# A change to a kernel

A Trainium2 kernel in raw Bass. Each change is traced through the code before it is run; then its result is given, and at the end why.

## The inputs

From the reference program:

~~~python
kernel_name = 'mk_recurrent_d1_jaxref_r8_84aeb4'
_drawn_inputs = setup_inputs
def setup_inputs(seed: int=0):
    np.random.seed(seed)
    _w = jnp.asarray
    def _L0_attn_setup():
        import jax, jax.numpy as jnp
        import numpy as np
        H = 512
        D = 1024
        N = 16
        K = 4
        R = 32
        BATCH = 1
        L = 256
        EPS = 1e-06
        def _rmsnorm(x, w):
            return x * jax.lax.rsqrt(jnp.mean(x * x, axis=-1, keepdims=True) + EPS) * w
        key = jax.random.key(seed)
        ks = jax.random.split(key, 10)
        s = 0.02
        return {'hidden_states': jax.random.normal(ks[0], (BATCH, L, H), jnp.float32), 'W_in': jax.random.normal(ks[1], (2 * D, H), jnp.float32) * s, 'conv_w': jax.random.normal(ks[2], (D, K), jnp.float32) * s, 'conv_b': jax.random.normal(ks[3], (D,), jnp.float32) * s, 'Wx': jax.random.normal(ks[4], (R + 2 * N, D), jnp.float32) * s, 'dt_ln_w': jnp.ones((R,), jnp.float32), 'b_ln_w': jnp.ones((N,), jnp.float32), 'c_ln_w': jnp.ones((N,), jnp.float32), 'Wdt': jax.random.normal(ks[5], (D, R), jnp.float32) * s, 'dt_bias': jax.random.normal(ks[6], (D,), jnp.float32) * s, 'A': -jnp.exp(jax.random.normal(ks[7], (D, N), jnp.float32) * 0.5), 'D_param': jnp.ones((D,), jnp.float32), 'W_out': jax.random.normal(ks[8], (H, D), jnp.float32) * s}
    _L0_attn_in = _L0_attn_setup()
    def _L0_ffn_setup():
        import jax, jax.numpy as jnp
        import numpy as np
        HIDDEN = 512
        INTER = 1376
        key = jax.random.key(seed)
        k0, k1, k2, k3 = jax.random.split(key, 4)
        scale_h = 1.0 / np.sqrt(HIDDEN)
        scale_i = 1.0 / np.sqrt(INTER)
        return {'x': jax.random.normal(k0, (4, 32, HIDDEN), dtype=jnp.float32), 'w_gate': jax.random.normal(k1, (INTER, HIDDEN), dtype=jnp.float32) * scale_h, 'w_up': jax.random.normal(k2, (INTER, HIDDEN), dtype=jnp.float32) * scale_h, 'w_down': jax.random.normal(k3, (HIDDEN, INTER), dtype=jnp.float32) * scale_i}
    _L0_ffn_in = _L0_ffn_setup()
    _d = {'L0_attn_hidden_states': _L0_attn_in['hidden_states'], 'L0_attn_W_in': _L0_attn_in['W_in'], 'L0_attn_conv_w': _L0_attn_in['conv_w'], 'L0_attn_conv_b': _L0_attn_in['conv_b'], 'L0_attn_Wx': _L0_attn_in['Wx'], 'L0_attn_dt_ln_w': _L0_attn_in['dt_ln_w'], 'L0_attn_b_ln_w': _L0_attn_in['b_ln_w'], 'L0_attn_c_ln_w': _L0_attn_in['c_ln_w'], 'L0_attn_Wdt': _L0_attn_in['Wdt'], 'L0_attn_dt_bias': _L0_attn_in['dt_bias'], 'L0_attn_A': _L0_attn_in['A'], 'L0_attn_D_param': _L0_attn_in['D_param'], 'L0_attn_W_out': _L0_attn_in['W_out'], 'L0_ffn_w_gate': _L0_ffn_in['w_gate'], 'L0_ffn_w_up': _L0_ffn_in['w_up'], 'L0_ffn_w_down': _L0_ffn_in['w_down']}
    _x0 = _d['L0_attn_hidden_states']
    _d['L0_attn_hidden_states'] = jax.random.normal(jax.random.fold_in(jax.random.key(seed), 1), (4, 512, 512), dtype=_x0.dtype)
    del _x0
    return _d
def setup_inputs(seed=0):
    import zlib
    import numpy as np
    out = dict(_drawn_inputs(seed))
    spreads = {'L0_attn_dt_ln_w': (1.0, 0.2),
     'L0_attn_b_ln_w': (1.0, 0.2),
     'L0_attn_c_ln_w': (1.0, 0.2),
     'L0_attn_D_param': (1.0, 0.2)}
    factors = {}
    for name, (base, spread) in spreads.items():
        noise = np.random.default_rng([zlib.crc32(name.encode()), seed]).standard_normal(out[name].shape)
        drawn = base * np.exp(spread * noise) if base else spread * noise
        out[name] = jnp.asarray(drawn.astype(out[name].dtype))
    for name, factor in factors.items():
        out[name] = (out[name] * factor).astype(out[name].dtype)
    return out
~~~

## The kernel

This version passes the check below. Parts that the changes do not touch are left out, as marked.

~~~python
import numpy as np
import concourse.bass as bass
from concourse import mybir
from concourse.alu_op_type import AluOpType as ALU
from contextlib import ExitStack
NB, T, H, D, N, R, KC, I = 4, 512, 512, 1024, 16, 32, 4, 1376
P = 128
KH, KD, KI, TC = H // P, D // P, -(-I // P), T // P
HF = 2
JH = KD // HF
UNITS = N * HF
SLOTS = 2 * UNITS
SCANS = UNITS * JH
PAIRS = KD // 2
F = R + 2 * N
G = R + 1
FN = F + 1
LN_EPS, RMS_EPS = 1e-5, 1e-6
Z_MAX = 88.0
W_RING, HI_RING, B_RING, U_RING, H_BANKS = 2, 2, 2, 3, 2
FFN0, GATE1, OUT0, U0, DOWN0, GATE0 = 0, 11, 13, 17, 21, 27
ENTRIES = 29
TAIL_DOWN, TAIL_OUT = 29, 35
FIRST = [U0, U0 + 1, U0 + 2, U0 + 3, GATE0, GATE0 + 1]
LAST = list(range(OUT0 + 4)) + 2 * [TAIL_DOWN + d for d in range(6)] + [TAIL_OUT + o for o in range(4)]
N_SPLIT = 19
S_FFN, S_GATE1, S_XT, S_OUT, S_U, S_DOWN, S_GATE0 = 0, 22, 26, 27, 35, 43, 55
S_YB1, S_Z1, S_OT, S_YB0, S_SSM, S_DTT, S_Z0 = 1, 5, 36, 40, 48, 54, 57
S_TAIL_DOWN, S_TAIL_OUT = (36, 44), 53
def split_order():
    jobs = [(FFN0 + t, S_FFN + 2 * t) for t in range(KI)]
    jobs += [(GATE1 + e, S_GATE1 + 2 * e) for e in range(2)]
    jobs += [(U0 + e, S_U + 2 * e) for e in range(4)]
    jobs += [(GATE0 + e, S_GATE0 + 2 * e) for e in range(2)]
    return [(o, k, s) for o, (k, s) in enumerate(jobs)]
SPLITS = split_order()
HI_AT = {s + 1: (o, k) for o, k, s in SPLITS}
LO_AT = {s + 2: (o, k) for o, k, s in SPLITS}
ORDINAL = {k: o for o, k, s in SPLITS}
def dbu_buffer(s):
    return s % U_RING if s < SLOTS - 1 else 1
def dbu_free(s):
    before = max(r for r in range(s - SLOTS, s) if dbu_buffer(r % SLOTS) == dbu_buffer(s))
    return 2 * (before + 1)
def load_order(first, last):
    acts = [(2 * i + 0.5, "row", i) for i in range(UNITS - B_RING)]
    if not last:
# ... lines 48 to 61 left out
    after = {}
# ... lines 63 to 70 left out
def build(nc, x, w_ring, w_x, w_dt, conv_w, conv_b, a_par, d_par, ln_w, ident_d, out):
    fp32 = mybir.dt.float32
    fp32r = mybir.dt.float32r
    ACT = mybir.ActivationFunctionType
    AX = mybir.AxisListType
    ctx = ExitStack()
    with ctx:
        def sb(name, shape, dtype=fp32):
            return ctx.enter_context(nc.sbuf_tensor("sb_" + name, shape, dtype))
        def ps(name):
            return ctx.enter_context(nc.psum_tensor(name, [P, T], fp32))
        def sem(name):
            return ctx.enter_context(nc.semaphore(name))
# ... lines 84 to 103 left out
        nrm = sb("nrm", [P, TC, FN])
        cs = sb("cs", [P, TC, N])
        dtB = sb("dtB", [G + N, T])
        bb = sb("bb", [P, B_RING, T])
        dBu = sb("dBu", [P, U_RING, 2, T])
        h = sb("h", [P, 2, JH, T])
        yT = sb("yT", [P, TC, D])
        cth = sb("cth", [P, 2, T])
        gT = sb("gT", [P, KH, T])
        xio = sb("xio", [P, TC, H])
        S = sb("S", [P, KI, T])
        stats = sb("stats", [P, TC, 6])
        mv = sb("mv", [P, 3, TC])
        rstd = sb("rstd", [P, 2, TC])
        ms = sb("ms", [P, 3, TC, 3])
        pj = [ps(f"pj{i}") for i in range(4)]
        dA = [ps(f"dA{i}") for i in range(2)]
        hT = [ps(f"hT{i}") for i in range(H_BANKS)]
        first_ssm_bank = hT + dA
        first_u_bank = [hT[0]] + pj + pj[:3]
        first_z_bank = hT + pj[2:]
        tail_bank = dA + hT
        w_cache = nc.dram_tensor("w_cache", [N_SPLIT, P, 2, 2, H], fp32, kind="Internal").ap()
        b_dram = nc.dram_tensor("b_rows", [N, T], fp32, kind="Internal").ap()
        const_in = sem("const_in")
# ... lines 129 to 158 left out
        nrm_done = sem("nrm_done")
# ... lines 160 to 170 left out
        ud_done = sem("ud_done")
        dA_done = sem("dA_done")
        dBu_done = sem("dBu_done")
        scan_done = sem("scan_done")
        hT_ps = sem("hT_ps")
        y_done = sem("y_done")
        gt_ps = sem("gt_ps")
        gtt_done = sem("gtt_done")
        sg_done = sem("sg_done")
        fg_ps = sem("fg_ps")
        fu_ps = sem("fu_ps")
        fth_done = sem("fth_done")
        fs_done = sem("fs_done")
# ... lines 184 to 187 left out
        yb_ps = sem("yb_ps")
# ... lines 189 to 199 left out
        N_CONST = 16 * (len(consts) + 1)
        def last_one(b):
            return isinstance(b, int) and b == NB - 1
        def loaded(b, k):
            before = len(range(k % 2, len(FIRST), 2))
            if isinstance(b, int) and b == 0:
                return 16 * (before + k // 2 + 1 - (2 if k > OUT0 else 0))
            before += 13 if k % 2 == 0 else 12
            return 16 * (before + (b - 1) * 5 + ((k - OUT0) // 2 if k < U0 else (k - (U0 if last_one(b) else DOWN0)) // 2 + 2) + 1)
        def cached(b, o):
            return 16 * ((b - 1) * len(range(o % 2, N_SPLIT, 2)) + o // 2 + 1)
        def split(k):
            return len(FIRST) + ORDINAL[k] + 1
        def evacuated(c, j):
            return c * KD + j + 1 - JH
        def rows(dram, b):
            return dram[bass.ds(b, 1), :, :].rearrange("o (c p) h -> p (o c) h", p=P)
        def sequences(eng, body):
            body(0, True, False)
            with eng.Fori(1, NB - 1) as b:
                body(b, False, False)
            body(NB - 1, False, True)
# ... lines 222 to 224 left out
            def load(slot, source):
                sp.dma_start(ring[:, slot], w_ring[source]).then_inc(w_in[slot], 16)
            def write_b(c):
                sp.dma_start(b_dram, dtB[G:G + N, :]).then_inc(b_out, 16)
                sp.wait_ge(b_out, (c + 1) * 16)
            def row(m):
                sp.dma_start(bb[:, m % B_RING, :], b_dram[m % N, :].partition_broadcast(P)).then_inc(b_in[m % B_RING], 16)
# ... lines 232 to 241 left out
            def sequence(b, first, last):
                def used(k):
                    if last and k >= U0:
                        sp.wait_ge(tail_ps, k - U0 + 1)
                    elif k in ORDINAL:
                        sp.wait_ge(lo_done, split(k))
                        o = ORDINAL[k]
                        sp.dma_start(w_cache[o], w_sp[:, o % HI_RING].bitcast(fp32)).then_inc(wc_out[o % HI_RING], 16)
                    elif k < U0:
                        sp.wait_ge(op_ps, (b - 1) * KH + k - OUT0 + 1)
                    else:
                        sp.wait_ge(dn_ps, b * 3 * KH + 2 * (k - DOWN0) + 2)
                    nxt = k + W_RING
                    if first:
                        nxt = nxt + 4 if OUT0 <= nxt < U0 else nxt if nxt < ENTRIES else nxt - ENTRIES + OUT0
                    elif not last:
                        nxt = nxt + 4 if U0 <= nxt < DOWN0 else nxt if nxt < GATE0 else nxt - GATE0 + OUT0
                    if last and nxt >= len(LAST):
                        return
                    load(k % W_RING, LAST[nxt] if last else nxt)
                def from_cache(o):
                    c = b + 1 if o < 2 else b
                    if o < 2:
                        if first:
                            sp.wait_ge(wc_out[o], 16 * len(range(o, N_SPLIT, 2)))
                        sp.wait_ge(gt_ps, c * KD + 4 - 2 * o)
                    elif o < GATE1 + 2:
                        sp.wait_ge(fu_ps, b * KI + o - 1)
                    elif o < GATE1 + 4:
                        sp.wait_ge(gt_ps, b * KD + JH + 2 * (o - GATE1 - 2) + 2)
                    else:
                        sp.wait_ge(u_ps, (b + 1) * KD + 2 * (o - GATE1 - 4) + 2)
                    sp.dma_start(w_sp[:, o % HI_RING].bitcast(fp32), w_cache[o]).then_inc(wl_in[o % HI_RING], 16)
                for what, k, after in load_order(first, last):
                    if after == "x_last":
                        sp.wait_ge(out_dma, b * 16)
                    if what == "row":
                        sp.wait_ge(dBu_done, b * SLOTS + 2 * k + 2)
                        row(k + B_RING)
                    elif what == "used":
                        used(k)
                    elif what == "cached":
                        from_cache(k)
                    elif what == "b_rows":
                        sp.wait_ge(dBu_done, b * SLOTS + SLOTS - 1)
                        write_b(b + 1)
                        row(0)
                    if after == "x":
                        sp.dma_start(xio[:, :, :], rows(x, b + 1)).then_inc(x_in, 16)
                    if after == "xres":
                        sp.dma_start(xio[:, :, :], rows(x, b - 1)).then_inc(xr_in, 16)
                    if after == "store":
                        sp.dma_start(rows(out, b - 1), xio[:, :, :]).then_inc(out_dma, 16)
                    if after == "x_last":
                        sp.dma_start(xio[:, :, :], rows(x, b)).then_inc(xr_in, 16)
# ... lines 297 to 302 left out
        def _(act):
# ... lines 304 to 310 left out
            def round_x(c, k, bank):
                act.wait_ge(xT_ps, c * KH + k + 1)
                nc.scalar.copy(x_hi[:, k, :], bank[:, :]).then_inc(xh_done, 1)
            def round_w(slot, buf):
                nc.scalar.copy(w_hi[:, buf], ring[:, slot]).then_inc(hi_done, 1)
            def round_first(p):
                act.wait_ge(w_in[p % W_RING], 16 * (p // W_RING + 1))
                if p >= HI_RING:
                    act.wait_ge(u_ps, 2 * (p - HI_RING + 1))
                round_w(p % W_RING, p % HI_RING)
            def round_entry(b, o, k):
                act.wait_ge(w_in[k % W_RING], loaded(b, k))
                if o >= 2:
                    act.wait_ge(wc_out[o % HI_RING], 16 * (o // 2))
                if o < 2:
                    act.wait_ge(gt_ps, b * KD + JH)
                elif o < GATE1 + 2:
                    act.wait_ge(fu_ps, b * KI + o - 1)
                elif o < GATE1 + 4:
                    act.wait_ge(gt_ps, b * KD + JH + 2 * (o - GATE1 - 2) + 2)
                else:
                    act.wait_ge(u_ps, (b + 1) * KD + 2 * (o - GATE1 - 4) + 2)
                round_w(k % W_RING, o % HI_RING)
            def first_tap(c, j, bank):
                act.wait_ge(u_ps, c * KD + j + 1)
                if not (isinstance(c, int) and c == 0):
                    act.wait_ge(v_done, c * PAIRS)
                    act.wait_ge(ud_done, (c - 1) * KD + j + 1)
                nc.scalar.activation(un[:, j, :], bank[:, :], ACT.Identity, bias=cb[:, j:j + 1],
                                     scale=cw[:, j, KC - 1:KC]).then_inc(tap0_done, 1)
            def conv_tanh(c, j):
                act.wait_ge(tap_done, (c * KD + j + 1) * (KC - 1))
                if j >= 2:
                    act.wait_ge(u_done, c * KD + j - 1)
                nc.scalar.activation(cth[:, j % 2, :], un[:, j, :], ACT.Tanh).then_inc(th_done, 1)
            def conv_plus1(c, j):
                act.wait_ge(th_done, c * KD + j + 1)
                nc.scalar.activation(cth[:, j % 2, :], cth[:, j % 2, :], ACT.Copy, bias=1.0).then_inc(th1_done, 1)
            def copy_squares(t, p_ssm):
                nc.scalar.copy(ssm[:, t, :], p_ssm)
                nc.scalar.activation(nrm[:, t, 0:R], p_ssm[:, :, 0:R], ACT.Square)
                nc.scalar.activation(nrm[:, t, G:FN], p_ssm[:, :, R:F], ACT.Square).then_inc(sq_done, 1)
            def squares(c):
                act.wait_ge(ssm_ps, c + 1)
                act.wait_ge(cs_done, c)
                copy_squares(slice(0, TC), pj[3][:, 0:TC * F].rearrange("p (c f) -> p c f", f=F))
            def hand_dt(c, bank):
                act.wait_ge(dtT_ps, c + 1)
                if not (isinstance(c, int) and c == 0):
                    act.wait_ge(z_ps, c * KD)
                    act.wait_ge(b_out, c * 16)
                nc.scalar.copy(dtB[:, :], bank[0:G + N, :]).then_inc(dtT_done, 1)
            def softplus_exp(c, j, bank):
                act.wait_ge(z_ps, c * KD + j + 1)
                r = j % JH
                nc.scalar.activation(delta[:, j, :], bank[:, :], ACT.Relu)
                nc.scalar.activation(xio[:, r, :], bank[:, :], ACT.Abs).then_inc(za_done, 1)
                act.wait_ge(za_done, evacuated(c, j))
                nc.scalar.activation(xio[:, r, :], xio[:, r, :], ACT.Exp, scale=-1.0).then_inc(ze_done, 1)
            def softplus_log(c, j):
                act.wait_ge(ze_done, c * KD + j + 1)
                nc.scalar.activation(xio[:, j % JH, :], xio[:, j % JH, :], ACT.Ln, bias=1.0).then_inc(sp_done, 1)
            def gate_tanh(c, j, bank):
                act.wait_ge(gt_ps, c * KD + j + 1)
                nc.scalar.activation(sgate[:, j, :], bank[:, :], ACT.Tanh, scale=0.5).then_inc(gtt_done, 1)
            for p in range(HI_RING):
                round_first(p)
# ... lines 378 to 397 left out
                for j in (2 * p, 2 * p + 1):
                    act.wait_ge(z_ps, j + 1)
                    nc.scalar.activation(xio[:, j, :], first_z_bank[j][:, :], ACT.Exp).then_inc(ze_done, 1)
                for j in (2 * p, 2 * p + 1):
                    softplus_log(0, j)
            gate_tanh(0, 1, pj[1])
            def sequence(b, first, last):
                def decay(s):
                    hf = s // UNITS
                    for e in range(2):
                        g = 2 * s + e
                        n, j = g // JH % N, hf * JH + g % JH
                        if n == 0 and e == 0:
                            act.wait_ge(del_done, b * PAIRS + j // 2 + 1)
                        if not (first and g < 2):
                            act.wait_ge(scan_done, b * SCANS + g - 1)
                        nc.scalar.activation(dA[g % 2][:, :], delta[:, j, :], ACT.Exp,
                                             scale=apar[:, j, n:n + 1]).then_inc(dA_done, 1)
                def side(s):
                    if first and s < 2:
                        gate_tanh(0, s + 2, pj[s])
                    t = (s - S_FFN - 4) // 2
                    if s % 2 == 0 and 0 <= t < KI:
                        act.wait_ge(fg_ps, b * KI + t + 1)
                        if not first:
                            act.wait_ge(dn_ps, b * 3 * KH)
                        nc.scalar.activation(S[:, t, :], pj[2 * t % 3][:, :], ACT.Tanh, scale=0.5).then_inc(fth_done, 1)
                    j = s - S_Z1 - 3 + JH
                    if JH <= j < KD:
# ... lines 427 to 447 left out
                    if last:
                        if s in (S_TAIL_DOWN[0] + 9, S_TAIL_DOWN[1] + 9):
# ... lines 450 to 452 left out
                            for c in (2 * m, 2 * m + 1):
                                nc.scalar.activation(gT[:, c, :], pj[c][:, :], ACT.Tanh, scale=0.5).then_inc(gth_done, 1)
                        return
                    j = s - S_U - 4
# ... lines 457 to 463 left out
                    if (s - S_DOWN) % 3 == 0 and 0 <= e < KH:
                        act.wait_ge(dn_ps, b * 3 * KH + 3 * e + 3)
                        if e == 0 and not first:
                            act.wait_ge(oT_ps, b * TC)
                        nc.scalar.activation(gT[:, e, :], pj[(e + 1) % 2][:, :], ACT.Tanh, scale=0.5).then_inc(gth_done, 1)
                    if s == S_SSM + 5:
                        squares(b + 1)
# ... lines 471 to 479 left out
                        if j == 0 and not first:
                            act.wait_ge(out_dma, b * 16)
                        softplus_exp(b + 1, j, pj[3])
                    if s in (S_Z0 + 5, S_Z0 + 6):
                        for j in (0, 1) if s == S_Z0 + 5 else (2, 3):
                            softplus_log(b + 1, j)
                for s in range(SLOTS):
                    decay(s)
                    side(s)
                    if s in HI_AT and first:
                        round_entry(b, *HI_AT[s])
            sequences(act, sequence)
        @block.gpsimd
        def _(pool):
            pool.wait_ge(init_done, 2)
            def power_ln(c):
                pool.wait_ge(ln_var, c + 1)
                nc.gpsimd.tensor_tensor(rstd[:, 1, :], rstd[:, 0, :], half[:, 0:TC], ALU.pow).then_inc(ln_rstd, 1)
            def power_rms(c):
                pool.wait_ge(mse_done, (c + 1) * 2)
                nc.gpsimd.tensor_tensor(ms[:, 2].rearrange("p c g -> p (c g)"), ms[:, 1].rearrange("p c g -> p (c g)"),
                                        half[:, :], ALU.pow).then_inc(rms_done, 1)
            def rest_w(slot, buf, count):
                pool.wait_ge(hi_done, count)
                nc.gpsimd.tensor_tensor(w_lo[:, buf], ring[:, slot], w_hi[:, buf].bitcast(fp32),
                                        ALU.subtract).then_inc(lo_done, 1)
            def conv_silu(c, j):
                pool.wait_ge(th1_done, c * KD + j + 1)
                nc.gpsimd.tensor_tensor(un[:, j, :], cth[:, j % 2, :], un[:, j, :], ALU.mult).then_inc(u_done, 1)
            def step_size(c, p):
                pool.wait_ge(sp_done, c * KD + 2 * p + 2)
                pair = slice(2 * p, 2 * p + 2)
                nc.gpsimd.tensor_tensor(delta[:, pair, :], delta[:, pair, :], xio[:, slice(2 * (p % 2), 2 * (p % 2) + 2), :],
                                        ALU.add).then_inc(del_done, 1)
            def inputs(c, p):
                pool.wait_ge(del_done, c * PAIRS + p + 1)
                pair = slice(2 * p, 2 * p + 2)
                nc.gpsimd.tensor_tensor(v[:, pair, :], delta[:, pair, :], un[:, pair, :], ALU.mult).then_inc(v_done, 1)
            def times_gate(b, j):
                pool.wait_ge(yu_done, b * KD + j + 1)
                nc.gpsimd.tensor_tensor(u[:, j, :], u[:, j, :], sgate[:, j, :], ALU.mult).then_inc(yg_done, 1)
            power_ln(0)
            for p in range(HI_RING):
                rest_w(p % W_RING, p % HI_RING, p + 1)
            for j in range(KD):
                p = j // 2 + HI_RING
                if j % 2 == 0 and p < len(FIRST):
                    rest_w(p % W_RING, p % HI_RING, p + 1)
# ... lines 528 to 530 left out
            def sequence(b, first, last):
                for s in range(SLOTS):
                    i, hf = s // 2, s // UNITS
                    j = hf * JH + 2 * (s % 2)
                    if s % 2 == 0:
                        pool.wait_ge(b_in[i % B_RING], b * 16 * (UNITS // B_RING) + 16 * (i // B_RING + 1))
                    if s % UNITS < 2:
                        pool.wait_ge(v_done, b * PAIRS + j // 2 + 1)
                    if not (first and dbu_free(s) <= 0):
                        pool.wait_ge(scan_done, b * SCANS + dbu_free(s))
                    nc.gpsimd.tensor_tensor(dBu[:, dbu_buffer(s), :, :], v[:, j:j + 2, :],
                                            bb[:, i % B_RING, :].unsqueeze(1).to_broadcast([P, 2, T]),
                                            ALU.mult).then_inc(dBu_done, 1)
                    if s == 0:
                        if not first:
                            step_size(b, 1)
                        inputs(b, 1)
                    if s in LO_AT and first:
                        o, k = LO_AT[s]
                        rest_w(k % W_RING, o % HI_RING, split(k))
                    j = s - S_YB1 - 7 + JH
                    if JH <= j < KD and not first:
                        times_gate(b - 1, j)
                    if s == 14:
                        step_size(b, 2)
                    if s == 16:
                        inputs(b, 2)
                    if s == 18:
                        step_size(b, 3)
                    if s == 20:
                        inputs(b, 3)
                    if s == 24 and not last:
                        power_ln(b + 1)
                    j = s - S_YB0 - 11
                    if 0 <= j < JH:
                        times_gate(b, j)
                    if last:
                        continue
                    j = s - S_U - 8
                    if 0 <= j < KD:
                        conv_silu(b + 1, j)
                    if s == S_DTT + 1:
                        power_rms(b + 1)
                    if s == SLOTS - 1:
                        step_size(b + 1, 0)
                        inputs(b + 1, 0)
            sequences(pool, sequence)
            for j in range(JH, KD):
                times_gate(NB - 1, j)
        @block.vector
        def _(dve):
            nc.vector.memset(half[:, :], -0.5).then_inc(init_done, 1)
            nc.vector.memset(nrm[:, :, R:G], 1.0).then_inc(init_done, 1)
            xT_bank = [pj[2], pj[3], pj[2], pj[3]]
            def ln_stats(c, t):
                if isinstance(c, int) and c == 0:
                    dve.wait_ge(x0_in[t], 16)
                elif t == 0:
                    dve.wait_ge(x_in, c * 16)
                nc.vector.bn_stats(stats[:, t, :], xio[:, t, :]).then_inc(ln_stat, 1)
            def ln_variance(c):
                dve.wait_ge(ln_stat, (c + 1) * TC)
                nc.vector.tensor_tensor(mv[:, 0, :], stats[:, :, 1], stats[:, :, 4], ALU.add).then_inc(ln_aggr, 1)
                nc.vector.tensor_tensor(mv[:, 1, :], stats[:, :, 1], stats[:, :, 4], ALU.subtract).then_inc(ln_aggr, 1)
                nc.vector.tensor_tensor(mv[:, 2, :], stats[:, :, 2], stats[:, :, 5], ALU.add).then_inc(ln_aggr, 1)
                dve.wait_ge(ln_aggr, c * 6 + 3)
                nc.vector.tensor_scalar(mv[:, 0, :], mv[:, 0, :], 0.5, None, ALU.mult).then_inc(ln_aggr, 1)
                nc.vector.tensor_tensor(mv[:, 1, :], mv[:, 1, :], mv[:, 1, :], ALU.mult).then_inc(ln_aggr, 1)
                nc.vector.tensor_scalar(mv[:, 2, :], mv[:, 2, :], 1.0 / H, LN_EPS, ALU.mult, ALU.add).then_inc(ln_aggr, 1)
                dve.wait_ge(ln_aggr, c * 6 + 6)
                nc.vector.scalar_tensor_tensor(out=rstd[:, 0, :], in0=mv[:, 1, :], scalar=0.25, in1=mv[:, 2, :],
                                               op0=ALU.mult, op1=ALU.add).then_inc(ln_var, 1)
            def ln_apply(c, t):
                if t == 0:
                    dve.wait_ge(ln_rstd, c + 1)
                nc.vector.tensor_scalar(xio[:, t, :], xio[:, t, :], mv[:, 0, t:t + 1], rstd[:, 1, t:t + 1],
                                        ALU.subtract, ALU.mult).then_inc(xn_done, 1)
            def rest_x(c, k, bank):
                dve.wait_ge(xh_done, c * KH + k + 1)
                nc.vector.tensor_tensor(x_lo[:, k, :], bank[:, :], x_hi[:, k, :].bitcast(fp32),
                                        ALU.subtract).then_inc(xT_done, 1)
            def taps(c, j, bank):
                acc = un[:, j, :]
                for k in range(1, KC):
                    if k == 1:
                        dve.wait_ge(tap0_done, c * KD + j + 1)
                    else:
                        dve.wait_ge(tap_done, (c * KD + j) * (KC - 1) + k - 1)
                    nc.vector.scalar_tensor_tensor(
                        out=acc[:, k:T], in0=bank[:, 0:T - k], scalar=cw[:, j, KC - 1 - k:KC - k],
                        in1=acc[:, k:T], op0=ALU.mult, op1=ALU.add).then_inc(tap_done, 1)
            def rms_squares(c):
                dve.wait_ge(sq_done, c + TC)
                nc.vector.tensor_reduce(ms[:, 0, :, 0:1], nrm[:, :, 0:R], AX.X, ALU.add).then_inc(ms_done, 1)
                nc.vector.tensor_reduce(ms[:, 0, :, 1:3], nrm[:, :, G:FN].rearrange("p c (g n) -> p c g n", n=N),
                                        AX.X, ALU.add).then_inc(ms_done, 1)
                dve.wait_ge(ms_done, (c + 1) * 2)
                nc.vector.tensor_scalar(ms[:, 1, :, 0:1], ms[:, 0, :, 0:1], 1.0 / R, RMS_EPS, ALU.mult, ALU.add).then_inc(mse_done, 1)
                nc.vector.tensor_scalar(ms[:, 1, :, 1:3], ms[:, 0, :, 1:3], 1.0 / N, RMS_EPS, ALU.mult, ALU.add).then_inc(mse_done, 1)
# ... lines 630 to 642 left out
            def hand_c(c):
                dve.wait_ge(nrm_done, (c + 1) * 2)
                nc.vector.tensor_copy(cs[:, :, :], nrm[:, :, G + N:FN]).then_inc(cs_done, 1)
            def gate_silu(c, j, bank):
                dve.wait_ge(gtt_done, c * KD + j + 1)
                nc.vector.scalar_tensor_tensor(out=sgate[:, j, :], in0=sgate[:, j, :], scalar=1.0, in1=bank[:, :],
                                               op0=ALU.add, op1=ALU.mult).then_inc(sg_done, 1)
            def add_ud(b, j, bank):
                dve.wait_ge(yb_ps, b * KD + j + 1)
                dve.wait_ge(ud_done, b * KD + j + 1)
                nc.vector.tensor_tensor(u[:, j, :], u[:, j, :], bank[:, :], ALU.add).then_inc(yu_done, 1)
            def scale_g(t, bank):
                nc.vector.scalar_tensor_tensor(out=gT[:, t, :], in0=bank[:, :], scalar=0.25, in1=gT[:, t, :],
                                               op0=ALU.mult, op1=ALU.mult).then_inc(og_done, 1)
            def ffn_silu(b, t, bank):
                dve.wait_ge(gth_done, b * KH + t + 1)
                nc.vector.scalar_tensor_tensor(out=gT[:, t, :], in0=gT[:, t, :], scalar=1.0, in1=bank[:, :],
                                               op0=ALU.add, op1=ALU.mult).then_inc(g_done, 1)
# ... lines 661 to 684 left out
            def sequence(b, first, last):
                def add_state(c_b, i, c):
                    n, hf = i % N, i // N
                    y = yT[:, c, hf * JH * P:(hf + 1) * JH * P]
                    cn = cs[:, c, n:n + 1]
                    dve.wait_ge(hT_ps, c_b * UNITS * TC + i * TC + c + 1)
                    if n == 0:
                        dve.wait_ge(cs_done, c_b + 1)
                        nc.vector.tensor_scalar(y, hT[c % H_BANKS][:, :], cn, None, ALU.mult).then_inc(y_done, 1)
                    else:
                        dve.wait_ge(y_done, c_b * UNITS * TC + (i - 1) * TC + c + 1)
                        nc.vector.scalar_tensor_tensor(out=y, in0=hT[c % H_BANKS][:, :], scalar=cn, in1=y,
                                                       op0=ALU.mult, op1=ALU.add).then_inc(y_done, 1)
                def side(s):
                    if first and 1 <= s < 3:
                        gate_silu(0, s + 1, pj[s - 1])
                    if s == 1 and not first:
                        dve.wait_ge(y_done, b * UNITS * TC)
                        hand_c(b)
                    j = s - S_YB1 - 2 + JH
                    if JH <= j < KD and not first:
                        add_ud(b - 1, j, pj[3])
                    t = (s - S_FFN - 4) // 2
                    if 0 <= t < KI and s % 2 == 0:
                        dve.wait_ge(fth_done, b * KI + t + 1)
                        nc.vector.scalar_tensor_tensor(out=S[:, t, :], in0=S[:, t, :], scalar=1.0, in1=pj[2 * t % 3][:, :],
                                                       op0=ALU.add, op1=ALU.mult).then_inc(fs_done, 1)
                    if 0 <= t < KI and s % 2 == 1:
                        dve.wait_ge(fu_ps, b * KI + t + 1)
# ... lines 714 to 737 left out
                    if 0 <= c < TC and not first:
                        if c == 0:
                            dve.wait_ge(xr_in, b * 16)
                        dve.wait_ge(oT_ps, (b - 1) * TC + c + 1)
                        nc.vector.tensor_tensor(xio[:, c, :], xio[:, c, :], pj[3][:, :], ALU.add).then_inc(o_done, 1)
                    j = s - S_YB0 - 2
                    if 0 <= j < JH:
# ... lines 745 to 764 left out
                for s in range(SLOTS):
                    i, part = s // 2, s % 2
                    dve.wait_ge(dBu_done, b * SLOTS + s + 1)
                    for e in range(2):
                        g = 2 * s + e
                        dve.wait_ge(dA_done, b * SCANS + g + 1)
                        nc.vector.tensor_tensor_scan(h[:, i % 2, 2 * part + e, :], dA[g % 2][:, :], dBu[:, dbu_buffer(s), e, :],
                                                     0.0, ALU.mult, ALU.add).then_inc(scan_done, 1)
                    for c in (2 * part, 2 * part + 1):
                        if i > 0:
                            add_state(b, i - 1, c)
                        elif not first:
                            add_state(b - 1, UNITS - 1, c)
                    side(s)
            sequences(dve, sequence)
            b = NB - 1
            for c in range(TC):
                i = UNITS - 1
                dve.wait_ge(hT_ps, b * UNITS * TC + i * TC + c + 1)
                dve.wait_ge(y_done, b * UNITS * TC + (i - 1) * TC + c + 1)
                y = yT[:, c, JH * P:D]
                nc.vector.scalar_tensor_tensor(out=y, in0=hT[c % H_BANKS][:, :], scalar=cs[:, c, N - 1:N], in1=y,
                                               op0=ALU.mult, op1=ALU.add).then_inc(y_done, 1)
            for j in range(JH, KD):
                add_ud(b, j, tail_bank[j - JH])
            for c in range(TC):
                dve.wait_ge(last_ps, c + 1)
                scale_g(c, pj[c])
                if c == 0:
                    dve.wait_ge(xr_in, NB * 16)
                dve.wait_ge(og_done, b * TC + c + 1)
                nc.vector.tensor_tensor(xio[:, c, :], gT[:, c, :], xio[:, c, :], ALU.add).then_inc(o_done, 1)
        @block.tensor
        def _(pe):
            def transpose_x(c, k, bank):
                if k == 0:
                    pe.wait_ge(xn_done, (c + 1) * TC)
                for t in range(TC):
                    done = nc.tensor.transpose(bank[:, t * P:(t + 1) * P], xio[:, t, k * P:(k + 1) * P], ident[:, :])
                done.then_inc(xT_ps, 1)
            def first_from_x(bank):
# ... lines 806 to 816 left out
                done.then_inc(u_ps, 1)
            def from_x(bank, buf, part, ready, new_x=None):
                hi, lo = w_hi[:, buf, part], w_lo[:, buf, part]
                products = [(w, xs, kk) for w, xs in ((lo, x_hi), (hi, x_lo), (hi, x_hi)) for kk in range(KH)]
                for p, (w, xs, kk) in enumerate(products):
                    if new_x is not None and p <= KH:
                        pe.wait_ge(xT_done if p == KH else xh_done, new_x + (KH if p == KH else p + 1))
                    done = nc.tensor.matmul(bank[:, :], w[:, kk * P:(kk + 1) * P], xs[:, kk, :],
                                            start=(p == 0), stop=(p == len(products) - 1))
                done.then_inc(ready, 1)
            def to_ssm(dst, t, j):
                return nc.tensor.matmul(dst, un[:, j, t * P:(t + 1) * P], wx[:, j, :], start=(j == 0), stop=(j == KD - 1))
            def transpose_dt(c, bank):
                pe.wait_ge(nrm_done, (c + 1) * 2)
                for t in range(TC):
                    done = nc.tensor.matmul(bank[0:G + N, t * P:(t + 1) * P], nrm[:, t, 0:G + N], ident[:, :],
                                            start=True, stop=True)
                done.then_inc(dtT_ps, 1)
            def to_delta(c, j, bank):
                if j == 0:
                    pe.wait_ge(dtT_done, c + 1)
                nc.tensor.matmul(bank[:, :], wdt[:, j * P:(j + 1) * P], dtB[0:G, :],
                                 start=True, stop=True).then_inc(z_ps, 1)
# ... lines 840 to 876 left out
            def sequence(b, first, last):
                def weights(k):
                    if k in ORDINAL and first:
                        pe.wait_ge(lo_done, split(k))
                    elif k in ORDINAL:
                        pe.wait_ge(wl_in[ORDINAL[k] % HI_RING], cached(b, ORDINAL[k]))
                    else:
                        pe.wait_ge(w_in[k % W_RING], loaded(b, k))
                def y_back(c_b, j, bank):
                    for c in range(TC):
                        done = nc.tensor.transpose(bank[:, c * P:(c + 1) * P], yT[:, c, j * P:(j + 1) * P], ident[:, :])
                    done.then_inc(yb_ps, 1)
                def misc(s):
                    j = s - S_YB1 + JH
                    if JH <= j < KD and not first:
                        if j == JH:
                            pe.wait_ge(y_done, b * UNITS * TC)
                            pe.wait_ge(za_done, evacuated(b, JH - 1))
                        else:
                            pe.wait_ge(yu_done, (b - 1) * KD + j)
                        y_back(b - 1, j, pj[3])
                    j = s - S_Z1 + JH
                    if JH <= j < KD:
# ... lines 900 to 927 left out
                        done.then_inc(oT_ps, 1)
                    j = s - S_YB0
                    if 0 <= j < JH:
                        if j > 0:
                            pe.wait_ge(yu_done, b * KD + j)
                        else:
                            pe.wait_ge(y_done, b * UNITS * TC + N * TC)
                            if first:
                                pe.wait_ge(xT_done, (b + 2) * KH)
                            else:
                                pe.wait_ge(o_done, b * TC)
                        y_back(b, j, pj[3])
                    if last:
# ... lines 941 to 1061 left out
                        tail_out(b, j)
                for s in range(SLOTS):
                    i, part = s // 2, s % 2
                    if part == 0:
                        pe.wait_ge(scan_done, b * SCANS + (i + 1) * JH)
                    for c in (2 * part, 2 * part + 1):
                        if not (first and i == 0 and c < 2):
                            pe.wait_ge(y_done, b * UNITS * TC + i * TC + c - 1)
                        for j in range(JH):
                            done = nc.tensor.transpose(hT[c % H_BANKS][:, j * P:(j + 1) * P], h[:, i % 2, j, c * P:(c + 1) * P],
                                                       ident[:, :])
                        done.then_inc(hT_ps, 1)
                    misc(s)
                    column(s)
            def tail_weights(b, j):
                k = U0 + 12 + j // 2
                if j % 2 == 0:
                    pe.wait_ge(w_in[k % W_RING], loaded(b, k))
                pe.wait_ge(yg_done, b * KD + j + 1)
                return ring[:, k % W_RING, j % 2, :]
            def tail_out(b, j):
                w = tail_weights(b, j)
                if j == 0:
                    pe.wait_ge(g_done, (b + 1) * TC)
                for c in range(TC):
                    done = nc.tensor.matmul(pj[c][:, :], u[:, j, c * P:(c + 1) * P], w, start=(j == 0), stop=False)
                if j in (1, 3):
                    done.then_inc(tail_ps, 1)
            sequences(pe, sequence)
            b = NB - 1
            for c in range(TC):
                pe.wait_ge(y_done, b * UNITS * TC + (UNITS - 1) * TC + c + 1)
                for j in (JH, JH + 1):
                    done = nc.tensor.transpose(tail_bank[j - JH][:, c * P:(c + 1) * P], yT[:, c, j * P:(j + 1) * P], ident[:, :])
                    if c == TC - 1:
                        done.then_inc(yb_ps, 1)
            for j in (JH + 2, JH + 3):
                for c in range(TC):
                    done = nc.tensor.transpose(tail_bank[j - JH][:, c * P:(c + 1) * P], yT[:, c, j * P:(j + 1) * P], ident[:, :])
                done.then_inc(yb_ps, 1)
            for j in range(JH, KD - 2):
                tail_out(b, j)
# ... lines 1104 to 1108 left out
def kernel(**inputs):
    import concourse.bacc as bacc
    from concourse.bass_utils import run_bass_kernel_spmd
    def get(name):
        return np.asarray(inputs[name])
    def tiles(w):
        return np.ascontiguousarray(w.reshape(-1, P, w.shape[1]).transpose(1, 0, 2))
    def pad(w, rows):
        return np.concatenate([w, np.zeros((rows - w.shape[0], w.shape[1]), w.dtype)])
    def columns(w):
        return w.reshape(KH, P, -1, P).transpose(2, 1, 0, 3).reshape(-1, P, KH * P)
    def entry(w):
        return w.reshape(-1, 2, P, H).transpose(0, 2, 1, 3)
# ... lines 1122 to 1151 left out
    for name in arrays:
        arrays[name] = np.ascontiguousarray(arrays[name])
        args.append(nc.dram_tensor(name, arrays[name].shape, mybir.dt.float32, kind="ExternalInput").ap())
    out = nc.dram_tensor("out", (NB, T, H), mybir.dt.float32, kind="ExternalOutput").ap()
# ... lines 1156 to 1159 left out
~~~

## The check

Each version is built for the chip and then run in the instruction-level simulator with its race detector on. The run must end, and the outputs must be finite and agree with the reference within bounds. A version can fail by a data race, a semaphore race, a deadlock, NaN or inf, wrong values, a read of memory that it has not written, or a refusal by the build. The simulator fills memory that was never written with NaN and refuses most reads of bytes that still belong to an earlier tile.

## Change 1, to the kernel above

~~~diff
--- before.py
+++ after.py
@@ -37,6 +37,13 @@
 HI_AT = {s + 1: (o, k) for o, k, s in SPLITS}
 LO_AT = {s + 2: (o, k) for o, k, s in SPLITS}
 ORDINAL = {k: o for o, k, s in SPLITS}
+def handed_over(u):
+    return (0,)
+OFF = [(u, c) for u in range(UNITS) for c in handed_over(u)]
+OFF_ADDS = [(u, c) for u, c in OFF if u % N > 0]
+ON = [(u, c) for u in range(UNITS) for c in range(TC) if (u, c) not in OFF]
+def done_by(acts, u, c):
+    return len([a for a in acts if a <= (u, c)])
 def dbu_buffer(s):
     return s % U_RING if s < SLOTS - 1 else 1
 def dbu_free(s):
@@ -108,7 +115,8 @@
         dBu = sb("dBu", [P, U_RING, 2, T])
         h = sb("h", [P, 2, JH, T])
         yT = sb("yT", [P, TC, D])
-        cth = sb("cth", [P, 2, T])
+        part = sb("part", [P, 2, H])
+        cs_act = sb("cs_act", [P, TC, N])
         gT = sb("gT", [P, KH, T])
         xio = sb("xio", [P, TC, H])
         S = sb("S", [P, KI, T])
@@ -119,6 +127,7 @@
         pj = [ps(f"pj{i}") for i in range(4)]
         dA = [ps(f"dA{i}") for i in range(2)]
         hT = [ps(f"hT{i}") for i in range(H_BANKS)]
+        cth = v[:, 0:2]
         first_ssm_bank = hT + dA
         first_u_bank = [hT[0]] + pj + pj[:3]
         first_z_bank = hT + pj[2:]
@@ -174,6 +183,9 @@
         scan_done = sem("scan_done")
         hT_ps = sem("hT_ps")
         y_done = sem("y_done")
+        ev_done = sem("ev_done")
+        yp_done = sem("yp_done")
+        csa_done = sem("csa_done")
         gt_ps = sem("gt_ps")
         gtt_done = sem("gtt_done")
         sg_done = sem("sg_done")
@@ -353,6 +365,7 @@
             def squares(c):
                 act.wait_ge(ssm_ps, c + 1)
                 act.wait_ge(cs_done, c)
+                act.wait_ge(csa_done, c)
                 copy_squares(slice(0, TC), pj[3][:, 0:TC * F].rearrange("p (c f) -> p c f", f=F))
             def hand_dt(c, bank):
                 act.wait_ge(dtT_ps, c + 1)
@@ -401,6 +414,9 @@
                 for j in (2 * p, 2 * p + 1):
                     softplus_log(0, j)
             gate_tanh(0, 1, pj[1])
+            act.wait_ge(nrm_done, 2)
+            nc.scalar.copy(cs_act[:, :, :], nrm[:, :, G + N:FN]).then_inc(csa_done, 1)
+            act.wait_ge(csa_done, 1)
             def sequence(b, first, last):
                 def decay(s):
                     hf = s // UNITS
@@ -483,9 +499,32 @@
                     if s in (S_Z0 + 5, S_Z0 + 6):
                         for j in (0, 1) if s == S_Z0 + 5 else (2, 3):
                             softplus_log(b + 1, j)
+                def take_state(c_b, i, c, no_first):
+                    hf, n = i // N, i % N
+                    act.wait_ge(hT_ps, c_b * UNITS * TC + i * TC + c + 1)
+                    if n == 0:
+                        if not no_first:
+                            act.wait_ge(yb_ps, (c_b - 1) * KD + (hf + 1) * JH)
+                        dst = yT[:, c, hf * JH * P:(hf + 1) * JH * P]
+                    else:
+                        q = OFF_ADDS.index((i, c))
+                        if not (no_first and q < 2):
+                            act.wait_ge(yp_done, c_b * len(OFF_ADDS) + q - 1)
+                        dst = part[:, q % 2, :]
+                    nc.scalar.activation(dst, hT[c % H_BANKS][:, :], ACT.Copy, scale=cs_act[:, c, n:n + 1]).then_inc(ev_done, 1)
                 for s in range(SLOTS):
                     decay(s)
                     side(s)
+                    for i, c in OFF:
+                        if s == 2 * i + 2:
+                            take_state(b, i, c, first)
+                        elif s == 2 * i + 2 - SLOTS and not first:
+                            take_state(b - 1, i, c, False)
+                    if s == 1 and not first:
+                        act.wait_ge(nrm_done, (b + 1) * 2)
+                        act.wait_ge(ev_done, b * len(OFF))
+                        nc.scalar.copy(cs_act[:, :, :], nrm[:, :, G + N:FN]).then_inc(csa_done, 1)
+                        act.wait_ge(csa_done, b + 1)
                     if s in HI_AT and first:
                         round_entry(b, *HI_AT[s])
             sequences(act, sequence)
@@ -518,6 +557,14 @@
             def times_gate(b, j):
                 pool.wait_ge(yu_done, b * KD + j + 1)
                 nc.gpsimd.tensor_tensor(u[:, j, :], u[:, j, :], sgate[:, j, :], ALU.mult).then_inc(yg_done, 1)
+            def add_part(c_b, i, c):
+                q, hf = OFF_ADDS.index((i, c)), i // N
+                pool.wait_ge(ev_done, c_b * len(OFF) + done_by(OFF, i, c))
+                before = [p for p in range(q) if OFF_ADDS[p][1] == c and OFF_ADDS[p][0] // N == hf]
+                if before:
+                    pool.wait_ge(yp_done, c_b * len(OFF_ADDS) + before[-1] + 1)
+                y = yT[:, c, hf * JH * P:(hf + 1) * JH * P]
+                nc.gpsimd.tensor_tensor(y, y, part[:, q % 2, :], ALU.add).then_inc(yp_done, 1)
             power_ln(0)
             for p in range(HI_RING):
                 rest_w(p % W_RING, p % HI_RING, p + 1)
@@ -548,6 +595,11 @@
                     if s in LO_AT and first:
                         o, k = LO_AT[s]
                         rest_w(k % W_RING, o % HI_RING, split(k))
+                    for m, c in OFF_ADDS:
+                        if s == 2 * m + 4:
+                            add_part(b, m, c)
+                        elif s == 2 * m + 4 - SLOTS and not first:
+                            add_part(b - 1, m, c)
                     j = s - S_YB1 - 7 + JH
                     if JH <= j < KD and not first:
                         times_gate(b - 1, j)
@@ -575,6 +627,9 @@
                         step_size(b + 1, 0)
                         inputs(b + 1, 0)
             sequences(pool, sequence)
+            for m, c in OFF_ADDS:
+                if SLOTS <= 2 * m + 4 and m < UNITS - 1:
+                    add_part(NB - 1, m, c)
             for j in range(JH, KD):
                 times_gate(NB - 1, j)
         @block.vector
@@ -692,14 +747,14 @@
                         dve.wait_ge(cs_done, c_b + 1)
                         nc.vector.tensor_scalar(y, hT[c % H_BANKS][:, :], cn, None, ALU.mult).then_inc(y_done, 1)
                     else:
-                        dve.wait_ge(y_done, c_b * UNITS * TC + (i - 1) * TC + c + 1)
+                        dve.wait_ge(y_done, c_b * len(ON) + done_by(ON, i - 1, c))
                         nc.vector.scalar_tensor_tensor(out=y, in0=hT[c % H_BANKS][:, :], scalar=cn, in1=y,
                                                        op0=ALU.mult, op1=ALU.add).then_inc(y_done, 1)
                 def side(s):
                     if first and 1 <= s < 3:
                         gate_silu(0, s + 1, pj[s - 1])
                     if s == 1 and not first:
-                        dve.wait_ge(y_done, b * UNITS * TC)
+                        dve.wait_ge(y_done, b * len(ON))
                         hand_c(b)
                     j = s - S_YB1 - 2 + JH
                     if JH <= j < KD and not first:
@@ -771,9 +826,9 @@
                         nc.vector.tensor_tensor_scan(h[:, i % 2, 2 * part + e, :], dA[g % 2][:, :], dBu[:, dbu_buffer(s), e, :],
                                                      0.0, ALU.mult, ALU.add).then_inc(scan_done, 1)
                     for c in (2 * part, 2 * part + 1):
-                        if i > 0:
+                        if i > 0 and (i - 1, c) in ON:
                             add_state(b, i - 1, c)
-                        elif not first:
+                        elif i == 0 and not first and (UNITS - 1, c) in ON:
                             add_state(b - 1, UNITS - 1, c)
                     side(s)
             sequences(dve, sequence)
@@ -781,7 +836,10 @@
             for c in range(TC):
                 i = UNITS - 1
                 dve.wait_ge(hT_ps, b * UNITS * TC + i * TC + c + 1)
-                dve.wait_ge(y_done, b * UNITS * TC + (i - 1) * TC + c + 1)
+                if (i - 1, c) in ON:
+                    dve.wait_ge(y_done, b * len(ON) + done_by(ON, i - 1, c))
+                else:
+                    dve.wait_ge(yp_done, (b + 1) * len(OFF_ADDS) - len(handed_over(i)) - len(handed_over(i - 1)) + done_by([(i - 1, d) for d in handed_over(i - 1)], i - 1, c))
                 y = yT[:, c, JH * P:D]
                 nc.vector.scalar_tensor_tensor(out=y, in0=hT[c % H_BANKS][:, :], scalar=cs[:, c, N - 1:N], in1=y,
                                                op0=ALU.mult, op1=ALU.add).then_inc(y_done, 1)
@@ -890,7 +948,8 @@
                     j = s - S_YB1 + JH
                     if JH <= j < KD and not first:
                         if j == JH:
-                            pe.wait_ge(y_done, b * UNITS * TC)
+                            pe.wait_ge(y_done, b * len(ON))
+                            pe.wait_ge(yp_done, b * len(OFF_ADDS))
                             pe.wait_ge(za_done, evacuated(b, JH - 1))
                         else:
                             pe.wait_ge(yu_done, (b - 1) * KD + j)
@@ -931,7 +990,8 @@
                         if j > 0:
                             pe.wait_ge(yu_done, b * KD + j)
                         else:
-                            pe.wait_ge(y_done, b * UNITS * TC + N * TC)
+                            pe.wait_ge(y_done, b * len(ON) + done_by(ON, N - 1, TC))
+                            pe.wait_ge(yp_done, b * len(OFF_ADDS) + done_by(OFF_ADDS, N - 1, TC))
                             if first:
                                 pe.wait_ge(xT_done, (b + 2) * KH)
                             else:
@@ -1065,8 +1125,12 @@
                     if part == 0:
                         pe.wait_ge(scan_done, b * SCANS + (i + 1) * JH)
                     for c in (2 * part, 2 * part + 1):
-                        if not (first and i == 0 and c < 2):
-                            pe.wait_ge(y_done, b * UNITS * TC + i * TC + c - 1)
+                        before = (i, c - H_BANKS) if c >= H_BANKS else (i - 1, c + TC - H_BANKS)
+                        if not first or before[0] >= 0:
+                            if before in ON or (UNITS - 1, before[1]) in ON and before[0] < 0:
+                                pe.wait_ge(y_done, b * len(ON) + (done_by(ON, *before) if before[0] >= 0 else done_by(ON, UNITS - 1, before[1]) - len(ON)))
+                            else:
+                                pe.wait_ge(ev_done, b * len(OFF) + (done_by(OFF, *before) if before[0] >= 0 else done_by(OFF, UNITS - 1, before[1]) - len(OFF)))
                         for j in range(JH):
                             done = nc.tensor.transpose(hT[c % H_BANKS][:, j * P:(j + 1) * P], h[:, i % 2, j, c * P:(c + 1) * P],
                                                        ident[:, :])
@@ -1090,7 +1154,7 @@
             sequences(pe, sequence)
             b = NB - 1
             for c in range(TC):
-                pe.wait_ge(y_done, b * UNITS * TC + (UNITS - 1) * TC + c + 1)
+                pe.wait_ge(y_done, b * len(ON) + done_by(ON, UNITS - 2, TC) + c + 1)
                 for j in (JH, JH + 1):
                     done = nc.tensor.transpose(tail_bank[j - JH][:, c * P:(c + 1) * P], yT[:, c, j * P:(j + 1) * P], ident[:, :])
                     if c == TC - 1:
~~~

### Trace

1. Hunks, in order.
 - Constants: `handed_over(u)` returns `(0,)`. `OFF` holds (u,0) for 32 units, `OFF_ADDS` drops u=0 and u=16 (30 entries), and `ON` holds c=1..3 (96 entries).
 - SBUF: `cth` buffer removed, `part` [P,2,512] and `cs_act` [P,4,16] added; `cth` becomes `v[:, 0:2]`.
 - Semaphores: `ev_done`, `yp_done`, `csa_done`.
 - ACT: `squares` waits `csa_done`; `cs_act` filled before the sequences and at s == 1; `take_state` reads `hT[0]` and writes `yT` or `part`.
 - Pool: `add_part` adds `part` into `yT`, with a remainder after the sequences.
 - DVE: skips c=0 and recounts `y_done`; its tail still does every c of unit 31.
 - PE: recounted waits in `misc`, in the hT transposes and in the tail.

2. `cth` on `v[:, 0:2]`: can ACT write it while Pool's dBu still reads v? Slots with hf=0 (s<32) read v[0:4], and the last even one is s=30. `conv_tanh` of b+1 waits `tap_done`. The DVE taps behind that count follow ACT's first tap at slot 39 or later (`j = s - S_U - 4` is printed; its body is partly left out) and DVE's own waits `dBu_done, b * SLOTS + s + 1`. Slot 30 is therefore finished. At the other end, `conv_silu` runs on Pool at slots 43..50, and `inputs(b + 1, 0)` rewrites v[0:2] at slot 63, behind the `sp_done` wait of `step_size(b + 1, 0)`. No conflict shows.

3. `cs_act`: who writes it before the first read? ACT copies it after `nrm_done` 2 and waits `csa_done` 1; the first read is at s=2. For b≥1 the read for unit 31 of b-1 falls at s=0 and the refill at s=1, behind `ev_done, b * len(OFF)`. `squares(b+1)` waits `csa_done` b+1, the count just reached by that refill (by the initial copy for b=0). Closed.

4. `part` ring: entry q goes to slot q%2. The write waits `yp_done` c_b*30+q-1, so add q-2 is finished. For q=0 of a later sequence the wait is c_b*30-1, which covers q=28 of the previous one, also slot 0. `add_part` waits `ev_done` c_b*32+u+1; for u=1 that is 2, which covers the direct write of u=0 into `yT`, and for u=17 it is 18, covering u=16. The first write into yT by ACT waits `yb_ps`, so the previous transposes have read it. The ring holds.

5. Names and operands: does the local `part` in DVE and PE loops shadow the tensor? `take_state` sits in the ACT scope and `add_part` in the Pool scope, and neither printed scope assigns `part`. Pool touches only SBUF (`yT`, `part`). ACT reads PSUM with a [P,1] scale, which the Trainium skill describes as a pointer operand of an ACTIVATE. Net SBUF growth is 256 bytes per partition.

6. `misc`: y_back at slot 1 waits `yp_done, b * 30`. The last such add is m=31 at Pool slot 2 of sequence b, which needs `ev_done` for (31,0) from ACT slot 0. Pool slot 2 needs dBu buffer 2, freed by the previous slot 62. No loop appears there. The YB0 waits are `y_done` 48 and `yp_done` 15, matching units 0..15.

7. hT bank reuse on PE. For c=2, `before = (i, 0)`, which is in OFF, so PE waits `ev_done, b * len(OFF) + done_by(OFF, *before)` = b*32+i+1. First trip, b=0, i=0, slot 1: count 1, supplied by ACT at s=2. That take waits `hT_ps` 1, from PE slot 0. Middle, i=16, slot 33: count 17, supplied at ACT slot 34. The DVE order is compatible: `decay(2i+2)` needs only scans through slot 2i+1. ACT's `side(2i+2)` runs before the take; whether it waits on a PE result of slot 2i+1 depends on `column`, which is left out, so that is not decided.

8. For c=0 at i=0 of b≥1, `before` is (-1,2): the test `(UNITS - 1, before[1]) in ON` holds, and the wait is b*96 + 95 - 96 = b*96-1, which is (31,2) of the previous sequence. For c=1 it is b*96. Both counts match the ON order.

9. Last trip of a sequence: i=31, slot 63, c=2. `before = (31, 0)`, in OFF, so PE waits `ev_done` ≥ b*32+32. Who makes increment number 32? `if s == 2 * i + 2` with i=31 asks for s=64, and `range(SLOTS)` ends at 63. The other branch, `elif s == 2 * i + 2 - SLOTS and not first`, performs it at s=0 of the next sequence. For b=0, 1 and 2 ACT reaches slot 0 of the next sequence and supplies 32, 64 and 96.

10. And for b = NB-1 = 3? Takes on ACT: sequence 0 does units 0..30, 31 increments; sequences 1, 2 and 3 each do unit 31 of the previous one plus units 0..30, 32 apiece. The total is 31 + 96 = 127. PE at slot 63 of the last sequence waits 3*32+32 = 128. Could something after `sequences(act, sequence)` on ACT supply it? The printed ACT block ends there, followed by `@block.gpsimd`; the only `ev_done` increment is in `take_state`, and its calls are the two just counted. `ev_done` is new and first appears in this diff, so no left-out line of the older code increments it.

11. Does DVE's tail replace that increment? Its c=0 pass reads `hT[0]` and increments `y_done`, to b*96+94. PE's wait for c=2 no longer looks at `y_done`, because (31,0) is not in ON. DVE then finishes c=0 and c=1, and at c=2 waits `hT_ps, b * UNITS * TC + i * TC + c + 1`, the transpose PE has not issued. PE stays at `ev_done` 128 and DVE behind it.

12. Remaining counts: DVE's tail c=0 waits `yp_done` 4*30-1-1+1 = 119, and Pool's remainder adds m=30 as q=28, reaching 90+29 = 119. PE's tail waits `y_done` b*96+93+c+1, matching DVE's four increments. These tail figures are consistent; only the bank-reuse wait of unit 31 lacks a producer.

13. Forecast: the undecided `side` ordering of step 7 is only possible, while step 10 holds on every schedule that reaches the end of the last sequence. The run should stop with PE waiting for `ev_done` 128 while it stands at 127, so output rows of the last sequence are never completed: a hang.

Verdict before the run: it deadlocks (chance of passing: 3 in 100).

### Result

The version deadlocked.

~~~text
DeadlockException: Deadlock detected!
simulate(): machine quiescent with 44 timeline(s) still parked — deadlock:
  core 0 I-12484: parked on SemWait { wait: SyncWait { sync_type: semaphore, id: 156, ant_name: Some("ev_done"), wait_mode: sem_ge_imm, wait_value: Some(128), wait_reg: None }, receive_overhead_ns: 29 }
  core 0 I-1250
~~~

## Trying a fix

Step 10 found it: the parked `ev_done` wait for 128 is PE's reuse of `hT[0]` in unit 31 of the last sequence. The release must come from DVE's tail through `y_done`, at 3*96+94. The next wait, for `hT[1]`, also expects 94 and must become 95.

~~~diff
--- before.py
+++ after.py
@@ -1128,5 +1128,7 @@
                         before = (i, c - H_BANKS) if c >= H_BANKS else (i - 1, c + TC - H_BANKS)
                         if not first or before[0] >= 0:
-                            if before in ON or (UNITS - 1, before[1]) in ON and before[0] < 0:
+                            if last and before[0] == UNITS - 1:
+                                pe.wait_ge(y_done, b * len(ON) + done_by(ON, UNITS - 2, TC) + before[1] + 1)
+                            elif before in ON or (UNITS - 1, before[1]) in ON and before[0] < 0:
                                 pe.wait_ge(y_done, b * len(ON) + (done_by(ON, *before) if before[0] >= 0 else done_by(ON, UNITS - 1, before[1]) - len(ON)))
                             else:
~~~

DVE's tail supplies 94 after reading `hT[0]` and 95 after reading `hT[1]`, exactly the two new waits. Its first pass needs `yp_done` 119, which Pool reaches from ACT's slot 62 without PE's blocked transpose, so no cycle shows. No memory is added. The remaining risk is a y count in left-out lines or a race in the tail that the stop concealed; the earlier sequences evidently passed their waits, which favours success. Chance of passing: 87 in 100.

The patched version passed the check.

The pass confirms that PE leaves slot 63 of the last sequence and that the tail's order satisfies the race detector; the patched version was not run on a chip. The patch cures the fault: it waits for DVE's real reads and gives up no part of the change. The c=3 half is right by the counts, but no run tested it alone. No other printed place needs mending.

## Why change 1 failed

A wait needs as many increments as it names, and a bank-reuse wait must not be met before the read that empties the bank is done; both rules come from the code. Before the change DVE made every read, the tail's included, and one `y_done` count covered them all. A chip would hang too; the Trainium skill's page on debugging hangs lists unsatisfiable semaphore waits as a cause.

The trace in hindsight. The forecast was right, and step 10 decided it.

Step 12 left a gap: it passed over PE's c=3 wait at unit 31, where `done_by(ON, 31, 1)` gives 94, met by DVE's c=0 increment before the c=1 read of `hT[1]`. That early overwrite was not run, because PE never passed c=2.

Step 7's open doubt rested on the left-out `column` and parts of `side`. The park at unit 31 of the last sequence shows that PE got past every earlier such wait, and the patched version finishes with that order kept. Step 2 leaned on the unprinted place of the DVE taps; the patched version keeps that aliasing, so the simulator accepts it.

To carry over. When reads of a shared bank move to another engine and run a slot late into the next sequence, count the new semaphore's increments through the last sequence, and check that each bank-reuse wait there can be met, and only after the read that empties the bank, on whichever engine makes that read.
